# A change to a kernel

A Trainium2 kernel in raw Bass. Each change is traced through the code before it is run; then its result is given, and at the end why.

## The inputs

The reference program's inputs, by name, type and shape:

~~~text
x: float32 [6250, 128]
src: int32 [106250]
dst: int32 [106250]
edge_attr_20: float32 [106250, 20]
edge_weight: float32 [106250]
L0_gnn_W: float32 [128, 128]
L0_gnn_b: float32 [128]
L0_gnn_gamma: float32 [128]
L0_gnn_beta: float32 [128]
L1_gnn_W_in2f: float32 [128, 128]
L1_gnn_W_f1: float32 [128, 20]
L1_gnn_b_f1: float32 [128]
L1_gnn_W_f2: float32 [128, 128]
L1_gnn_b_f2: float32 [128]
L1_gnn_W_o1: float32 [128, 128]
L1_gnn_b_o1: float32 [128]
L1_gnn_W_o2: float32 [128, 128]
L1_gnn_b_o2: float32 [128]
L2_gnn_theta_w: float32 [4, 128, 128]
L2_gnn_theta_b: float32 [4, 128]
L2_gnn_phi_w: float32 [4, 128, 128]
L2_gnn_phi_b: float32 [4, 128]
L3_gnn_W1: float32 [128, 128]
L3_gnn_b1: float32 [128]
L3_gnn_W2: float32 [128, 128]
L3_gnn_b2: float32 [128]
~~~

## The kernel

This version passes the check below. Parts that the changes do not touch are left out, as marked.

~~~python
import concourse.bass as bass
from concourse import mybir
from contextlib import ExitStack
P = 128
N = 6250
E = 106250
F = 128
K_ATTR = 20
NT = -(-N // P)
N_PAD = NT * P
GROUP = 7
SIZES = [GROUP] * 6 + [5, 2]
STARTS = [sum(SIZES[:g]) for g in range(len(SIZES))]
NG = len(SIZES)
GN = GROUP * P
# ... lines 16 to 26 left out
ACCS = 4
# ... lines 28 to 32 left out
ALPHA = 0.01
SMU_S = 2.0 ** 0.5 * 2.5 * (1 - ALPHA)
SMU_G = (1 - ALPHA) / SMU_S
ROW_SUM = E_PAD
ROW_MAX = E_PAD + 1
LAYERS = 4
# ... lines 39 to 41 left out
def pieces(n, per):
    return [(t, min(per, n - t)) for t in range(0, n, per)]
def gnn_kernel(nc, x, src, dst, edge_attr, edge_weight, w0, b0, gamma, beta, w_in2f, w_f1, b_f1,
# ... lines 45 to 50 left out
    with ctx:
# ... lines 52 to 56 left out
        def sem(name, phase=True):
            s = ctx.enter_context(nc.semaphore(name))
            if phase:
                cleared.append(s)
            return s
        def wait(eng, s, value):
            if not isinstance(value, int) or value > 0:
                eng.wait_ge(s, value)
# ... lines 65 to 69 left out
        table = dram("table", (N_PAD, F))
# ... lines 71 to 75 left out
        acc_dram = [dram(f"acc{k}", (N_PAD + P, F)) for k in range(ACCS)]
        run_view = run_rows[0:E_PAD, :].rearrange("(p t) f -> p (t f)", t=T)
        fill_view = fill_rows[0:E_PAD, :].rearrange("(p t) f -> p (t f)", t=T)
        X = sb("X", [P, NT, F])
        TBL = sb("TBL", [P, NT, F])
        BASE = sb("BASE", [P, NT, F])
        HT = BASE[:, :, :].rearrange("p a b -> p (a b)")
        KEEP = sb("KEEP", [P, T])
        RESET = sb("RESET", [P, T])
# ... lines 85 to 98 left out
        WORK = sb("WORK", [P, 4 * HALF * F])
        RUN = WORK[:, 0:2 * HALF * F].rearrange("p (h t f) -> p h t f", h=2, t=HALF)
        FILL = WORK[:, 2 * HALF * F:].rearrange("p (h t f) -> p h t f", h=2, t=HALF)
        ACC = WORK[:, 0:2 * ACCS * GROUP * F].rearrange("p (s k t f) -> p s k t f", s=2, k=ACCS, t=GROUP)
# ... lines 103 to 128 left out
        NR = sb("NR", [P, 2, GROUP, F])
        FE = sb("FE", [P, 2, GROUP, F])
        FT = sb("FT", [P, 2, GN])
        raw = NR[:, :, :, :].rearrange("p a b f -> p (a b) f")
        stats = sb("stats", [P, 2 * NG, 6])
# ... lines 134 to 137 left out
        WO1 = sb("WO1", [P, F])
        WO2G = sb("WO2G", [P, F])
        WO2L = sb("WO2L", [P, F])
        WF2G = sb("WF2G", [P, F])
        WF2L = sb("WF2L", [P, F])
        WE = sb("WE", [P, LAYERS, 2 * F])
        W12 = sb("W12", [P, 2, F])
        cols = sb("cols", [P, 6])
        rowb = sb("rowb", [1, 4 + 2 * LAYERS, F])
        bias_o2 = sb("bias_o2", [P, F])
        bias_g = sb("bias_g", [P, 2, F])
        bias_e = sb("bias_e", [P, LAYERS, F])
# ... lines 150 to 156 left out
        GH = FT[:, :, 0:QUAD * P]
# ... lines 158 to 163 left out
        def gsl(g, first=0, n=None):
            a = STARTS[g] + first
            return slice(a, a + (SIZES[g] if n is None else n))
        def group_rows(ap, g):
            return ap[gsl(g).start * P:gsl(g).stop * P, :].rearrange("(t p) f -> p t f", p=P)
        def bank(i, n=1):
            return banks[i // 2][:, i % 2 * 512:(i % 2 + n) * 512]
        loads_s, loads_a, consts = sem("loads_s"), sem("loads_a"), sem("consts")
        order_v, order_p, order_a = sem("order_v"), sem("order_p"), sem("order_a")
        pe_done, cp_done = sem("pe_done"), sem("cp_done")
        blocks_ready, blocks_out = sem("blocks_ready"), sem("blocks_out")
        hot, counted = sem("hot"), sem("counted")
        ht_scaled, ht_turned, src_turned, src_sb = (sem(n) for n in ("ht_scaled", "ht_turned", "src_turned", "src_sb"))
        staged, reduced = sem("staged"), sem("reduced")
        stored = [sem(f"stored{i}") for i in range(2)]
        zeroed = [sem(f"zeroed{i}") for i in range(2)]
        rows_in = [sem(f"rows_in{i}") for i in range(2)]
        fill_in = [sem(f"fill_in{i}") for i in range(2)]
        attr_in = [sem(f"attr_in{i}") for i in range(2)]
        acc_in = [sem(f"acc_in{i}") for i in range(2)]
        spread, compared = sem("spread"), sem("compared")
        attr_turned, attr_sb = sem("attr_turned"), sem("attr_sb")
        hidden, gelu_done, filtered = sem("hidden"), sem("gelu_done"), sem("filtered")
        expanded, messaged = sem("expanded"), sem("messaged")
        summed, totalled = sem("summed"), sem("totalled")
        held = {e.engine: sem(f"held_{n}") for n, e in (("sp", nc.sync), ("pool", nc.gpsimd))}
        based, bn_ready, bn_root, bn_done = sem("based"), sem("bn_ready"), sem("bn_root"), sem("bn_done")
        rows_used, var_ready, std_ready = sem("rows_used"), sem("var_ready"), sem("std_ready")
        norm_ready, feat_ready = sem("norm_ready"), sem("feat_ready")
# ... lines 193 to 198 stand in the diff
        firsts = sem("firsts", phase=False)
        x_in = sem("x_in", phase=False)
        added = [sem(f"added{k}", phase=False) for k in range(ACCS)]
        class Total:
            gathers = 0
            rows = [0, 0]
            patches = 0
        total = Total()
        def clear():
            with nc.Block() as block:
                @block.sync
                def _(sp):
                    for s in cleared:
                        sp.sem_clear(s)
        class Steps:
            def __init__(self, eng, s):
                self.eng, self.s, self.n = eng, s, 0
            def did(self, ins):
                self.n += 1
                return ins.then_inc(self.s, 1)
            def join(self):
                wait(self.eng, self.s, self.n)
            def then(self, ins):
                self.did(ins)
                self.join()
        with nc.Block() as block:
            @block.gpsimd
            def _(pool):
                pool.memset(SRC[:, 0:T], 0).then_inc(consts, 1)
                pool.memset(DP[:, 1:T + 1], N).then_inc(consts, 1)
                pool.memset(DP[:, 0:1], -1).then_inc(consts, 1)
                pool.memset(WEIGHT[:], 0.0).then_inc(consts, 1)
                st = Steps(pool, order_p)
                st.did(pool.memset(ones[:], 1.0))
                st.did(pool.iota(iota_pi[:], [[1, 1]], base=0, channel_multiplier=1))
                st.did(pool.iota(iota_i[:], [[1, P]], base=0, channel_multiplier=0))
                st.join()
                pool.affine_select(out=ident[:], in_=ones[:], compare_op=ALU.is_equal, fill=0.0,
                                   base=0, pattern=[[-1, P]], channel_multiplier=1)
                pool.affine_select(out=lower[:], in_=ones[:], compare_op=ALU.is_ge, fill=0.0,
                                   base=0, pattern=[[-1, P]], channel_multiplier=1)
                pool.affine_select(out=upper[:], in_=ones[:], compare_op=ALU.is_ge, fill=0.0,
                                   base=0, pattern=[[1, P]], channel_multiplier=-1)
            @block.vector
            def _(dve):
                dve.memset(X[:, NT - 1, :], 0.0).then_inc(consts, 1)
                dve.memset(zeros[:], 0.0)
                dve.memset(neutral[:], -BIG)
                dve.memset(no_node[:], float(2 * N_PAD))
                dve.memset(ones_bf[:], 1.0)
                dve.memset(pick_one[:], 0.0)
                dve.memset(WB[:], 0.0)
                dve.memset(AT[:], 1.0)
            @block.sync
            def _(sp):
                n = 0
                def load(o, i, single=False):
                    nonlocal n
                    sp.dma_start(o, i, allow_slow_non_contiguous=single).then_inc(loads_s, 16)
                    n += 16
                sp.wait_ge(consts, 5)
                cut = FULL // 16 * 16
                for o, i in [(DP[:, 1:T + 1], dst), (SRC[:, 0:T], src), (WEIGHT[:, :], edge_weight)]:
                    load(o[0:cut, :], i[0:cut * T].rearrange("(p t) -> p t", t=T))
                    load(o[cut:FULL, :], i[cut * T:FULL * T].rearrange("(p t) -> p t", t=T))
                    load(o[FULL:FULL + 1, 0:REST], i[FULL * T:E].rearrange("(p t) -> p t", p=1))
                load(DP[1:FULL + 1, 0:1], dst[0:FULL * T].rearrange("(p t) -> p t", t=T)[:, T - 1:T], True)
                sp.dma_start(X[:, 0:NT - 1, :], x[0:(NT - 1) * P, :].rearrange("(t p) f -> p t f", p=P))\
                    .then_inc(x_in, 16)
                sp.dma_start(X[0:N - (NT - 1) * P, NT - 1, :], x[(NT - 1) * P:N, :]).then_inc(x_in, 16)
                sp.wait_ge(loads_s, n)
            @block.scalar
            def _(act):
# ... lines 272 to 276 left out
                for k, w in enumerate([w0, w_in2f, w_f2, w_o1, w_o2]):
# ... lines 278 to 283 left out
                for k, b in enumerate([b0, gamma, beta, b_f1, b_o1]):
                    load(cols[:, k:k + 1], b.rearrange("(p a) -> p a", a=1))
                for k, b in enumerate([b_f2, b_o2, b1, b2]):
# ... lines 287 to 290 left out
        clear()
        with nc.Block() as block:
            @block.tensor
            def _(pe):
                for k in range(NW):
                    wait(pe, cp_done, k - 3)
# ... lines 297 to 315 left out
            def _(act):
                for k in range(NW):
                    act.wait_ge(pe_done, k + 1)
                    p = bank(k % 4)[:, 0:F]
                    if k < 2:
                        last = act.copy(WT[:, k, :], p)
                    elif k in (2, 4):
                        g, lin = (WF2G, WF2L) if k == 2 else (WO2G, WO2L)
                        act.activation(g[:], p, ACT.Copy, scale=SMU_G)
                        last = act.activation(lin[:], p, ACT.Copy, scale=ALPHA)
                    elif k == 3:
                        last = act.copy(WO1[:], p)
                    else:
                        which, l = divmod(k - 5, LAYERS)
                        last = act.copy(WE[:, l, 0:F] if which == 0 else BASE[:, l, :], p)
                    last.then_inc(cp_done, 1)
                act.wait_ge(pe_done, NW + 1)
                act.copy(bias_o2[:], bank(4)[:, 0:F])
                act.copy(bias_g[:, :, :].rearrange("p a b -> p (a b)"), bank(4)[:, F:3 * F])
                act.copy(bias_e[:, :, :].rearrange("p a b -> p (a b)"), bank(5))
                act.wait_ge(pe_done, NW + 2)
                for j in range(QUAD):
                    act.copy(W1Q[:, j, :], bank(j)[0:KA, 0:F])
                    act.copy(W21Q[:, j, :], bank(4 + j)[0:KA, 0:F] if j > 1 else bank(j)[0:KA, F:2 * F])
                act.activation(cols[:, 5:6], cols[:, 4:5], ACT.Copy, scale=SMU_S)
            @block.gpsimd
            def _(pool):
                for j in range(QUAD):
                    pool.tensor_copy(WB[:, j, j * K_ATTR:(j + 1) * K_ATTR], wf1[:])
                    pool.tensor_copy(WB[:, j, KA - 1:KA], cols[:, 3:4])
                pool.memset(pick_one[:, KA - 1:KA], 1.0).then_inc(order_p, 1)
                pool.tensor_copy(first_dst[:], DP[:, 1:2])
                pool.affine_select(out=G[:, 0, :], in_=ones[:], compare_op=ALU.is_equal, fill=0.0,
                                   base=1, pattern=[[-1, P]], channel_multiplier=1)
                pool.affine_select(out=G[:, 1, :], in_=ones[:], compare_op=ALU.is_ge, fill=0.0,
                                   base=1 - P, pattern=[[-1, P]], channel_multiplier=1)
            @block.vector
            def _(dve):
                st = Steps(dve, order_v)
# ... lines 355 to 400 left out
        def node_stats(dve, st, g):
            s, n = g % 2, SIZES[g]
            for t in range(n):
                st.did(dve.bn_stats(stats[:, t, :], X[:, STARTS[g] + t, :]))
            st.join()
            wait(dve, feat_ready, g - 1)
            for t in range(n):
                st.did(dve.bn_aggr(mv[:, s, t, :], stats[:, t, :]))
            st.join()
            dve.tensor_single_scalar(norm[:, s, 0, 0:n], mv[:, s, 0:n, 1], EPS, ALU.add).then_inc(var_ready, 1)
        def node_scale(dve, st, g):
            s, n = g % 2, SIZES[g]
            dve.wait_ge(std_ready, g + 1)
            st.then(dve.reciprocal(norm[:, s, 1, 0:n], norm[:, s, 0, 0:n]))
            dve.scalar_tensor_tensor(norm[:, s, 2, 0:n], mv[:, s, 0:n, 0], -1.0, norm[:, s, 1, 0:n],
                                     ALU.mult, ALU.mult).then_inc(norm_ready, 1)
        def node_norm(act, g):
            s, n = g % 2, SIZES[g]
            act.wait_ge(var_ready, g + 1)
            act.activation(norm[:, s, 0, 0:n], norm[:, s, 0, 0:n], ACT.Sqrt).then_inc(std_ready, 1)
            act.wait_ge(norm_ready, g + 1)
            wait(act, turned, g - 1)
            for t in range(n):
                i = act.activation(FE[:, s, t, :], X[:, STARTS[g] + t, :], ACT.Relu,
                                   bias=norm[:, s, 2, t:t + 1], scale=norm[:, s, 1, t:t + 1])
            i.then_inc(feat_ready, 1)
        def turn_features(pe, g, b, source=None):
            for t in range(SIZES[g]):
                m = nc.tensor.transpose(bank(b + t // 4)[:, t % 4 * P:(t % 4 + 1) * P],
                                        FE[:, g % 2, t, :] if source is None else source(t), ident[:])
            return m
        def copy_turned(act, g, b):
            act.wait_ge(turned, g + 1)
            wait(act, projected, g - 1)
            for t, n in pieces(SIZES[g], 4):
                i = act.copy(FT[:, g % 2, t * P:(t + n) * P], bank(b + t // 4)[:, 0:n * P])
            i.then_inc(turned_sb, 1)
        def store_table(sp):
            for g in range(NG):
                sp.wait_ge(table_ready, g + 1)
                sp.dma_start(group_rows(table, g), TBL[:, gsl(g), :]).then_inc(table_out, 16)
        with nc.Block() as block:
            @block.vector
            def _(dve):
# ... lines 445 to 475 left out
                for g in range(NG):
                    dve.wait_ge(evicted, g + 1)
# ... lines 478 to 482 left out
                dve.tensor_single_scalar(bnp[:, 2:3], bnp[:, 1:2], EPS, ALU.add).then_inc(bn_ready, 1)
# ... lines 484 to 487 left out
                dve.tensor_tensor(bnp[:, 6:7], cols[:, 2:3], bnp[:, 5:6], ALU.subtract).then_inc(bn_done, 1)
# ... lines 489 to 500 left out
                dve.tensor_single_scalar(has, deg[:], 1.0, ALU.min).then_inc(order_v, 1)
# ... lines 502 to 505 left out
                for g in range(NG):
# ... lines 507 to 512 left out
                    i.then_inc(table_ready, 1)
# ... lines 514 to 529 left out
            def _(pe):
                def first_product(g):
                    pe.wait_ge(feat_ready, g + 1)
                    wait(pe, turned_sb, g)
                    turn_features(pe, g, 2).then_inc(turned, 1)
                    pe.wait_ge(turned_sb, g + 1)
                    wait(pe, evicted, g)
# ... lines 537 to 539 left out
                    m.then_inc(projected, 1)
# ... lines 541 to 552 left out
                for k in range(2 * TB):
                    which, b = divmod(k, TB)
                    w = min(P, T - b * P)
                    wait(pe, src_sb, k)
# ... lines 557 to 564 left out
                for g in range(NG):
                    pe.wait_ge(ht_scaled, g + 1)
                    wait(pe, table_ready, g - 1)
# ... lines 568 to 571 left out
            def _(act):
                for g in range(NG):
                    node_norm(act, g)
                    copy_turned(act, g, 2)
                    act.wait_ge(projected, g + 1)
# ... lines 577 to 579 left out
                    i.then_inc(evicted, 1)
                    if g > 0:
                        continue
                    for k in range(2 * TB):
# ... lines 584 to 586 left out
                        act.copy(srct[0:w, which, b, :], bank(1)[0:w, 0:P]).then_inc(src_sb, 1)
# ... lines 588 to 595 left out
                act.activation(tmpn[:, 6, :], deg[:], ACT.Sqrt, bias=ones[:, 0:1]).then_inc(order_a, 1)
            @block.gpsimd
            def _(pool):
                pool.wait_ge(blocks_ready, 1)
                pool.wait_ge(blocks_out, 32)
                for k, tiles in enumerate(splits):
                    for t in tiles:
                        pool.indirect_dma_start(BLK[:, t, :], None, dst_blocks,
                                                table_row(dst_blocks, idx_first[:, t:t + 1]))\
                            .then_inc(rows_landed[k], 16)
                    total.rows[k] += 16 * len(tiles)
            @block.sync
            def _(sp):
# ... lines 609 to 636 left out
                sp.wait_ge(table_out, 16 * NG)
        clear()
        def update(block, index, base, post, norm_x, weights, finish, before=None, scatter=False):
            before = before or {}
            on_v, on_a = finish
            def firsts_out(pool, g):
# ... lines 643 to 645 left out
                pool.wait_ge(table_ready, g + 1)
                for t in range(SIZES[g]):
                    k = STARTS[g] + t
                    pool.indirect_dma_start(fill_rows, table_row(fill_rows, idx_first[:, k:k + 1]),
                                            TBL[:, k, :], None).then_inc(firsts, 16)
            @block.gpsimd
            def _(pool):
                if "pool" in before:
                    before["pool"](pool)
                if index is not None:
                    for g in range(NG):
                        s = g % 2
                        wait(pool, rows_used, g - 1)
# ... lines 659 to 670 left out
            def _(dve):
# ... lines 672 to 674 left out
                def front(g):
                    s = g % 2
                    if index is not None:
                        dve.wait_ge(rows_landed[s], base[s] + 16 * sum(SIZES[s:g + 1:2]))
                        if not norm_x:
                            wait(dve, turned, g - 1)
                        post(dve, st, g, s).then_inc(rows_used, 1)
                        dve.wait_ge(rows_used, g + 1)
# ... lines 683 to 685 left out
                for g in range(NG + 1):
                    if g < NG:
                        front(g)
                    if g > 0 and on_v is not None:
                        dve.wait_ge(projected, g)
                        on_v(dve, g - 1)
            @block.scalar
            def _(act):
                if "act" in before:
                    before["act"](act)
                for g in range(NG + (1 if norm_x else 0)):
                    if norm_x and g < NG:
                        node_norm(act, g)
                    k = g - 1 if norm_x else g
                    if k >= 0:
                        copy_turned(act, k, 0)
                        if on_a is not None:
                            act.wait_ge(projected, k + 1)
                            on_a(act, k)
            @block.tensor
            def _(pe):
                if "pe" in before:
                    before["pe"](pe)
                for g in range(NG):
                    pe.wait_ge(feat_ready if norm_x else rows_used, g + 1)
                    wait(pe, turned_sb, g)
                    turn_features(pe, g, 0).then_inc(turned, 1)
                    pe.wait_ge(turned_sb, g + 1)
                    wait(pe, table_ready, g)
                    if on_v is not None and on_a is not None:
                        wait(pe, based, g)
                    for k, weight in enumerate(weights):
                        for t in range(SIZES[g]):
                            m = nc.tensor.matmul(bank(2 + 2 * k + t // 4)[:, t % 4 * F:(t % 4 + 1) * F],
                                                 FT[:, g % 2, t * P:(t + 1) * P], weight,
                                                 start=True, stop=True)
                    m.then_inc(projected, 1)
            @block.sync
            def _(sp):
                if "sp" in before:
                    before["sp"](sp)
                store_table(sp)
                sp.wait_ge(table_out, 16 * NG)
        def passing(maximum, times, pbase, leaders=False):
            base = total.gathers + times * (16 * T // RING)
            scale = RESET if maximum else KEEP
            op0, op1 = (ALU.add, ALU.max) if maximum else (ALU.mult, ALU.add)
            neutral_value = -BIG if maximum else 0.0
            def pool_part(pool):
                def body(it):
                    for j in range(UNROLL):
# ... lines 737 to 740 left out
                        pool.indirect_dma_start(G[:, s, :], None, table,
                                                table_row(table, stage[:, h, j % HALF:j % HALF + 1]))\
# ... lines 743 to 754 left out
            def act_part(act):
                def body(it):
                    for h in range(2):
                        wait(act, reduced, (it * 2 + h - 1) * HALF)
                        act.copy(stage[:, h, :], SRCF[:, ds(it * UNROLL + h * HALF, HALF)]).then_inc(staged, 1)
# ... lines 760 to 762 left out
            def dve_part(dve, st):
                st.then(dve.memset(RUN[:, 1, HALF - 1, :], neutral_value))
                def body(it):
                    for j in range(UNROLL):
                        h, k, s = j // HALF, j % HALF, j % RING
                        t = it * UNROLL + j
                        if k == 0:
                            wait(dve, stored[h], it * 16)
                        dve.wait_ge(landed[s], base + it * (16 * UNROLL // RING) + 16 * (j // RING + 1))
                        wait(dve, reduced, t)
                        hp, kp = (h, k - 1) if k else (1 - h, HALF - 1)
                        dve.scalar_tensor_tensor(RUN[:, h, k, :], RUN[:, hp, kp, :], scale[:, ds(t, 1)],
                                                 G[:, s, :], op0, op1).then_inc(reduced, 1)
                        if leaders:
                            q = j // QUAD
                            if j % QUAD == 0:
                                dve.wait_ge(spread, it * (UNROLL // QUAD) + q + 1)
                                wait(dve, compared, t - QUAD)
                            dve.scalar_tensor_tensor(FT[:, 0, j % (2 * QUAD) * P:(j % (2 * QUAD) + 1) * P]
                                                     if j % (2 * QUAD) < GROUP else NR[:, 0, 0, :],
# ... lines 783 to 788 left out
                st.then(dve.memset(carry_t[:, 0, :], neutral_value))
                dve.wait_ge(pe_done, 1)
                st.then(dve.tensor_tensor(carry_t[:, 0, 1:P], bank(0)[:, 0:P - 1],
                                          (CONT_R if maximum else CONT)[:, 1:P],
                                          ALU.add if maximum else ALU.mult))
# ... lines 794 to 798 left out
                if leaders:
                    trash = FILL[:, 0, 0:7, :].rearrange("p a b -> p (a b)")[:, 0:T]
                    st.then(dve.tensor_single_scalar(seg[:, 3:4], iota_p[:], float(N_PAD), ALU.add))
                    st.did(dve.tensor_single_scalar(SCAT[:], SCAT[:], 1.0, ALU.is_equal))
                    st.did(dve.tensor_scalar(trash, SRCF[:], seg[:, 3:4], None, ALU.subtract))
                    st.join()
                    st.then(dve.tensor_tensor(SCAT[:], SCAT[:], trash, ALU.mult))
                    st.then(dve.tensor_scalar(SCAT[:], SCAT[:], seg[:, 3:4], None, ALU.add))
            def pe_part(pe):
                def body(it):
                    for q in range(UNROLL // QUAD):
# ... lines 810 to 812 left out
                        wait(pe, compared, it * UNROLL + (q - 1) * QUAD)
# ... lines 814 to 847 left out
        def layer(maximum, index, post, norm_x, weights, finish, times=0, runs=1, leaders=False,
# ... lines 849 to 851 left out
            with nc.Block() as block:
                update(block, index, base, post, norm_x, weights, finish, before, scatter)
            clear()
            total.gathers += runs * (16 * T // RING)
            total.patches += runs * 32
            for s in range(2):
                total.rows[s] += runs * 16 * sum(SIZES[s::2])
        def post_gcn(bias):
            def post(dve, st, g, s):
                rows = NR[:, s, 0:SIZES[g], :]
                st.then(dve.tensor_tensor(rows, rows, TBL[:, gsl(g), :], ALU.add))
                st.then(dve.tensor_tensor(rows, rows, per_node(g), ALU.mult))
                if bias is None:
                    return dve.scalar_tensor_tensor(X[:, gsl(g), :], rows, 0.0, X[:, gsl(g), :],
                                                    ALU.max, ALU.add)
                return dve.tensor_tensor(FE[:, s, 0:SIZES[g], :], rows,
                                         bias_g[:, bias, :].unsqueeze(1).to_broadcast([P, SIZES[g], F]), ALU.add)
# ... lines 869 to 877 stand in the diff
            i.then_inc(table_ready, 1)
        def gcn_rows(dve, g):
            for t, n, ps in products(g):
# ... lines 881 to 894 stand in the diff
        layer(False, idx_sum, post_gcn(None), True, [WT[:, 1, :]], (None, plain_rows), leaders=True,
              scatter=True)
        QI = UNROLL // QUAD
        attr_view = attr_pad.rearrange("(p t) k -> p (t k)", t=T)
        with nc.Block() as block:
            @block.gpsimd
            def _(pool):
                pool.indirect_dma_start(HX[:, 2 * QUAD - 1, :], None, table,
                                        bass.IndirectOffsetOnAxis(first_dst[:].bitcast(u32), 0))\
                    .then_inc(patched, 16)
                def body(it):
                    for j in range(UNROLL):
                        h, a = j // HALF, j % ACCS
                        if j % HALF == 0:
                            hold(pool, staged, it * 2 + h + 1)
                        n = it * (16 * UNROLL // ACCS) + 16 * (j // ACCS)
                        hold(pool, added[a], n)
                        if j % QUAD == 0:
                            hold(pool, totalled, it * QI + j // QUAD + 1)
                        pool.indirect_dma_start(
                            acc_dram[a],
                            bass.IndirectOffsetOnAxis(stage[:, h, j % HALF:j % HALF + 1].bitcast(u32), 0),
                            TOT[:, j // QUAD % 2, a * F:(a + 1) * F], None, compute_op=ALU.add).then_inc(added[a], 16)
# ... lines 918 to 920 left out
                for a in range(ACCS):
                    pool.wait_ge(added[a], 16 * (T // ACCS))
            @block.sync
            def _(sp):
                def body(it):
                    for h in range(2):
                        c = it * 2 + h
                        hold(sp, attr_turned, (c - 1) * CQ)
                        sp.dma_start(AT[:, h, :, 0:KA - 1],
                                     attr_view[:, ds(c * HALF * K_ATTR, HALF * K_ATTR)]
                                     .rearrange("p (q k) -> p q k", q=CQ)).then_inc(attr_in[h], 16)
                        hold(sp, spread, (c - 1) * CQ)
                        sp.dma_start(SROW[:, h, :], src_rows[:, ds(c * HALF * P, HALF * P)])\
                            .then_inc(rows_in[h], 16)
                        hold(sp, expanded, (c - 1) * HALF)
                        sp.dma_start(FILL[:, h, :, :].rearrange("p t f -> p (t f)"),
                                     fill_view[:, ds(c * HALF * F, HALF * F)]).then_inc(fill_in[h], 16)
                body(0)
                with sp.Fori(1, ITERS) as it:
                    body(it)
            @block.tensor
            def _(pe):
                def turn(it, q):
# ... lines 944 to 947 left out
                    wait(pe, attr_sb, n)
                    nc.tensor.transpose(bank(0)[0:KA, 0:P], AT[:, h, k, :], ident[:])\
                        .then_inc(attr_turned, 1)
                def spread_src(it, q):
# ... lines 952 to 955 left out
                    wait(pe, compared, (n - 1) * QUAD)
                    nc.tensor.matmul(bank(6 + q % 2), ones_bf[:], SROW[:, h, k * QUAD * P:(k + 1) * QUAD * P],
                                     start=True, stop=True).then_inc(spread, 1)
                def hide(it, q):
                    n = it * QI + q
                    pe.wait_ge(attr_sb, n + 1)
                    wait(pe, gelu_done, n - 1)
# ... lines 963 to 965 left out
                    m.then_inc(hidden, 1)
                def filters(it, q):
                    n = it * QI + q
                    pe.wait_ge(gelu_done, n + 1)
                    wait(pe, messaged, (n - 1) * QUAD)
# ... lines 971 to 975 left out
                def sum_same(it, q):
# ... lines 977 to 979 left out
                    wait(pe, totalled, n)
# ... lines 981 to 1008 left out
            def _(act):
                def copy_attr(it, q):
                    n = it * QI + q
                    act.wait_ge(attr_turned, n + 1)
                    wait(act, filtered, n - 3)
                    act.copy(ATT[:, q % 4, :], bank(0)[0:KA, 0:P]).then_inc(attr_sb, 1)
                def gelu(it, q):
                    n = it * QI + q
                    act.wait_ge(hidden, n + 1)
                    wait(act, filtered, n - 1)
                    act.activation(GH[:, q % 2, :], bank(2 + q % 2), ACT.Gelu, scale=SMU_S)\
                        .then_inc(gelu_done, 1)
                def copy_totals(it, q):
                    n = it * QI + q
                    act.wait_ge(summed, n + 1)
                    for a in range(ACCS):
                        wait(act, added[a], (n - 1) * 16)
                    act.copy(TOT[:, q % 2, :], bank(1)).then_inc(totalled, 1)
                def body(it, first=False, last=False):
                    for q in range(QI):
                        if q % CQ == 0:
                            h = q // CQ
                            for a in range(ACCS):
                                wait(act, added[a], (it * 2 + h - 1) * (16 * HALF // ACCS))
                            act.copy(stage[:, h, :], SCAT[:, ds(it * UNROLL + h * HALF, HALF)])\
# ... lines 1034 to 1052 left out
            def _(dve):
                dve.wait_ge(patched, total.patches + 16)
                def expand(it, q):
                    n = it * QI + q
                    h = q // CQ % 2
                    for j in range(QUAD):
# ... lines 1059 to 1061 left out
                        wait(dve, messaged, t - 2 * QUAD + 1)
                        wait(dve, expanded, t)
                        dve.scalar_tensor_tensor(HX[:, s, :], HX[:, s - 1 if s else 2 * QUAD - 1, :],
                                                 KEEP[:, ds(t, 1)], FILL[:, h, k, :], ALU.mult, ALU.add)\
                            .then_inc(expanded, 1)
                        if j == 0:
                            dve.wait_ge(spread, n + 1)
                            wait(dve, summed, n - 3)
# ... lines 1070 to 1072 left out
                def message(it, q):
                    n = it * QI + q
                    dve.wait_ge(filtered, n + 1)
                    wait(dve, summed, n - 1)
                    dve.wait_ge(expanded, (n + 1) * QUAD)
                    for j in range(QUAD):
                        dve.scalar_tensor_tensor(MSG[:, q % 2, j, :],
                                                 bank(4 + q % 2)[:, j * F:(j + 1) * F],
                                                 WEIGHT[:, ds(n * QUAD + j, 1)], HX[:, q % 2 * QUAD + j, :],
                                                 ALU.mult, ALU.mult).then_inc(messaged, 1)
                def body(it, last=False):
                    for q in range(QI):
                        if not last or q + 1 < QI:
                            expand(it, q + 1)
                        message(it, q)
                expand(0, 0)
                body(0)
                with dve.Fori(1, ITERS - 1) as it:
                    body(it)
# ... lines 1092 to 1163 stand in the diff
                st.then(dve.tensor_tensor(rows, rows, BASE[:, gsl(g), :], ALU.add))
                if onto_x:
                    return dve.scalar_tensor_tensor(X[:, gsl(g), :], rows, 0.0, X[:, gsl(g), :],
                                                    ALU.max, ALU.add)
                return dve.tensor_single_scalar(FE[:, s, 0:SIZES[g], :], rows, 0.0, ALU.max)
# ... lines 1169 to 1176 stand in the diff
                  [WE_flat[:, ds((2 * l + 2 + k) * F, F)] for k in range(2)],
                  edgeconv_rows(bias_flat[:, ds((l + 1) * F, F)]), times=l, runs=LAYERS - 1)
        layer(True, idx_max, post_edgeconv(True), True, [W12[:, 0, :]], (gcn_rows, None))
        layer(False, idx_sum, post_gcn(0), False, [W12[:, 1, :]], (gcn_rows, None))
        last = passing(False, 0, total.patches)
        base = list(total.rows)
        with nc.Block() as block:
            @block.gpsimd
            def _(pool):
                last["pool"](pool)
                for g in range(NG):
                    s = g % 2
                    wait(pool, rows_used, g - 1)
                    for t in range(SIZES[g]):
                        k = STARTS[g] + t
                        pool.indirect_dma_start(NR[:, s, t, :], None, run_rows,
                                                table_row(run_rows, idx_sum[:, k:k + 1]))\
                            .then_inc(rows_landed[s], 16)
            @block.vector
            def _(dve):
                st = Steps(dve, order_v)
                last["dve"](dve, st)
                for g in range(NG):
                    s = g % 2
                    rows = NR[:, s, 0:SIZES[g], :]
                    dve.wait_ge(rows_landed[s], base[s] + 16 * sum(SIZES[s:g + 1:2]))
                    st.then(dve.tensor_tensor(rows, rows, TBL[:, gsl(g), :], ALU.add))
                    st.then(dve.tensor_tensor(rows, rows, per_node(g), ALU.mult))
                    st.then(dve.tensor_tensor(rows, rows, bias_g[:, 1, :].unsqueeze(1)
                                              .to_broadcast([P, SIZES[g], F]), ALU.add))
                    dve.tensor_tensor(X[:, gsl(g), :], X[:, gsl(g), :], rows, ALU.add).then_inc(rows_used, 1)
            @block.scalar
            def _(act):
                last["act"](act)
            @block.tensor
            def _(pe):
                last["pe"](pe)
            @block.sync
            def _(sp):
                last["sp"](sp)
                for g in range(NG):
                    sp.wait_ge(rows_used, g + 1)
                    a, b = gsl(g).start, min(gsl(g).stop, N // P)
                    sp.dma_start(out[a * P:b * P, :].rearrange("(t p) f -> p t f", p=P), X[:, a:b, :])\
                        .then_inc(table_out, 16)
                sp.dma_start(out[N // P * P:N, :], X[0:N % P, NT - 1, :]).then_inc(table_out, 16)
                sp.wait_ge(table_out, 16 * (NG + 1))
# ... lines 1224 to 1240 left out
~~~

## The check

Each version is built for the chip and then run in the instruction-level simulator with its race detector on. The run must end, and the outputs must be finite and agree with the reference within bounds. A version can fail by a data race, a semaphore race, a deadlock, NaN or inf, wrong values, a read of memory that it has not written, or a refusal by the build. The simulator fills memory that was never written with NaN and refuses most reads of bytes that still belong to an earlier tile.

## Change 1, to the kernel above

~~~diff
--- before.py
+++ after.py
@@ -193,6 +193,7 @@
         turned, turned_sb = sem("turned"), sem("turned_sb")
         projected, table_ready, evicted = sem("projected"), sem("table_ready"), sem("evicted")
         table_out = sem("table_out")
+        agg_turned, agg_sb, agg_projected = sem("agg_turned"), sem("agg_sb"), sem("agg_projected")
         landed = [sem(f"landed{i}", phase=False) for i in range(RING)]
         rows_landed = [sem(f"rows_landed{i}", phase=False) for i in range(2)]
         patched = sem("patched", phase=False)
@@ -869,9 +870,9 @@
             return post
         def per_node(g):
             return dinv[:, gsl(g)].unsqueeze(2).to_broadcast([P, SIZES[g], F])
-        def products(g, k=0):
+        def products(g, b=2):
             for t, n in pieces(SIZES[g], 4):
-                yield t, n, bank(2 + 2 * k + t // 4)[:, 0:n * F].rearrange("p (t f) -> p t f", f=F)
+                yield t, n, bank(b + t // 4)[:, 0:n * F].rearrange("p (t f) -> p t f", f=F)
         def plain_rows(act, g):
             for t, n, ps in products(g):
                 i = act.copy(TBL[:, gsl(g, t, n), :], ps)
@@ -881,14 +882,14 @@
                 i = dve.tensor_tensor(TBL[:, gsl(g, t, n), :], ps,
                                       dinv[:, gsl(g, t, n)].unsqueeze(2).to_broadcast([P, n, F]), ALU.mult)
             i.then_inc(table_ready, 1)
-        def edgeconv_rows(bias):
+        def edgeconv_rows(bias, theta_bank=2, phi_bank=4):
             def on_v(dve, g):
-                for t, n, ps in products(g, 1):
+                for t, n, ps in products(g, phi_bank):
                     i = dve.tensor_tensor(BASE[:, gsl(g, t, n), :], ps,
                                           bias.unsqueeze(1).to_broadcast([P, n, F]), ALU.add)
                 i.then_inc(based, 1)
             def on_a(act, g):
-                for t, n, ps in products(g, 0):
+                for t, n, ps in products(g, theta_bank):
                     i = act.copy(TBL[:, gsl(g, t, n), :], ps)
                 i.then_inc(table_ready, 1)
             return on_v, on_a
@@ -1092,72 +1093,6 @@
                 body(ITERS - 1, last=True)
         clear()
         total.patches += 16
-        with nc.Block() as block:
-            @block.sync
-            def _(sp):
-                for g in range(NG):
-                    s = g % 2
-                    wait(sp, rows_used, g - 1)
-                    for k in range(ACCS):
-                        sp.dma_start(ACC[:, s, k, 0:SIZES[g], :], group_rows(acc_dram[k], g))\
-                            .then_inc(acc_in[s], 16)
-            @block.vector
-            def _(dve):
-                st = Steps(dve, order_v)
-                for g in range(NG + 1):
-                    if g < NG:
-                        s = g % 2
-                        acc = [ACC[:, s, k, 0:SIZES[g], :] for k in range(ACCS)]
-                        dve.wait_ge(acc_in[s], 16 * ACCS * (g // 2 + 1))
-                        st.did(dve.tensor_tensor(acc[0], acc[0], acc[1], ALU.add))
-                        st.did(dve.tensor_tensor(acc[2], acc[2], acc[3], ALU.add))
-                        st.join()
-                        wait(dve, projected, g - 1)
-                        dve.tensor_tensor(FE[:, s, 0:SIZES[g], :], acc[0], acc[2], ALU.add)\
-                            .then_inc(rows_used, 1)
-                    if g > 0:
-                        dve.wait_ge(projected, g)
-                        for t, n in pieces(SIZES[g - 1], 4):
-                            k = gsl(g - 1, t, n)
-                            st.did(dve.tensor_tensor(X[:, k, :], X[:, k, :],
-                                                     bank(4 + t // 4)[:, 0:n * F].rearrange("p (t f) -> p t f", f=F),
-                                                     ALU.add))
-                        st.join()
-                        x_g = X[:, gsl(g - 1), :]
-                        dve.tensor_tensor(x_g, x_g, bias_o2[:, :].unsqueeze(1).to_broadcast([P, SIZES[g - 1], F]),
-                                          ALU.add).then_inc(evicted, 1)
-            @block.tensor
-            def _(pe):
-                for g in range(NG):
-                    s = g % 2
-                    pe.wait_ge(rows_used, g + 1)
-                    wait(pe, turned_sb, g)
-                    turn_features(pe, g, 0).then_inc(turned, 1)
-                    pe.wait_ge(turned_sb, g + 1)
-                    wait(pe, gelu_done, g)
-                    for t, n in pieces(SIZES[g], 4):
-                        m = nc.tensor.matmul(bank(2 + t // 4)[:, 0:n * P], WO1[:], FT[:, s, t * P:(t + n) * P],
-                                             start=True, stop=True)
-                    m.then_inc(hidden, 1)
-                    pe.wait_ge(gelu_done, g + 1)
-                    wait(pe, evicted, g)
-                    for t in range(SIZES[g]):
-                        o = bank(4 + t // 4)[:, t % 4 * F:(t % 4 + 1) * F]
-                        nc.tensor.matmul(o, NR[:, s, t, :], WO2G[:], start=True, stop=False)
-                        m = nc.tensor.matmul(o, FE[:, s, t, :], WO2L[:], start=False, stop=True)
-                    m.then_inc(projected, 1)
-            @block.scalar
-            def _(act):
-                for g in range(NG):
-                    s = g % 2
-                    copy_turned(act, g, 0)
-                    act.wait_ge(hidden, g + 1)
-                    for t, n in pieces(SIZES[g], 4):
-                        ps = bank(2 + t // 4)[:, 0:n * P].rearrange("p (t f) -> p t f", f=P)
-                        act.activation(NR[:, s, t:t + n, :], ps, ACT.Gelu, bias=cols[:, 5:6], scale=SMU_S)
-                        i = act.activation(FE[:, s, t:t + n, :], ps, ACT.Identity, bias=cols[:, 4:5])
-                    i.then_inc(gelu_done, 1)
-        clear()
         def post_edgeconv(onto_x):
             def post(dve, st, g, s):
                 rows = NR[:, s, 0:SIZES[g], :]
@@ -1169,8 +1104,111 @@
             return post
         WE_flat = WE[:, :, :].rearrange("p l f -> p (l f)")
         bias_flat = bias_e[:, :, :].rearrange("p l f -> p (l f)")
+        on_v, on_a = edgeconv_rows(bias_e[:, 0, :], 6, 0)
         with nc.Block() as block:
-            update(block, None, None, None, True, [WE[:, 0, 0:F], WE[:, 0, F:2 * F]], edgeconv_rows(bias_e[:, 0, :]))
+            @block.sync
+            def _(sp):
+                def table_rows(g):
+                    sp.wait_ge(table_ready, g + 1)
+                    sp.dma_start(group_rows(table, g), TBL[:, gsl(g), :]).then_inc(table_out, 16)
+                for g in range(NG):
+                    s = g % 2
+                    wait(sp, agg_projected, g - 1)
+                    for k in range(ACCS):
+                        sp.dma_start(ACC[:, s, k, 0:SIZES[g], :], group_rows(acc_dram[k], g))\
+                            .then_inc(acc_in[s], 16)
+                    if g >= 4:
+                        table_rows(g - 4)
+                for g in range(NG - 4, NG):
+                    table_rows(g)
+                sp.wait_ge(table_out, 16 * NG)
+            @block.vector
+            def _(dve):
+                st = Steps(dve, order_v)
+                def sums(g):
+                    acc = [ACC[:, g % 2, k, 0:SIZES[g], :] for k in range(ACCS)]
+                    dve.wait_ge(acc_in[g % 2], 16 * ACCS * (g // 2 + 1))
+                    st.did(dve.tensor_tensor(acc[0], acc[0], acc[1], ALU.add))
+                    st.did(dve.tensor_tensor(acc[2], acc[2], acc[3], ALU.add))
+                    st.join()
+                    dve.tensor_tensor(acc[0], acc[0], acc[2], ALU.add).then_inc(rows_used, 1)
+                sums(0)
+                for g in range(NG + 1):
+                    if g < NG:
+                        if g + 1 < NG:
+                            sums(g + 1)
+                        dve.wait_ge(agg_projected, g + 1)
+                        for t, n, ps in products(g, 4):
+                            k = gsl(g, t, n)
+                            i = dve.tensor_tensor(X[:, k, :], X[:, k, :], ps, ALU.add)
+                            i.then_inc(evicted, 1) if t + n == SIZES[g] else st.did(i)
+                        st.join()
+                        dve.wait_ge(evicted, g + 1)
+                        x_g = X[:, gsl(g), :]
+                        st.then(dve.tensor_tensor(x_g, x_g, bias_o2[:, :].unsqueeze(1)
+                                                  .to_broadcast([P, SIZES[g], F]), ALU.add))
+                        node_stats(dve, st, g)
+                        node_scale(dve, st, g)
+                    if g > 0:
+                        dve.wait_ge(projected, g)
+                        on_v(dve, g - 1)
+            @block.tensor
+            def _(pe):
+                for g in range(NG + 1):
+                    s = g % 2
+                    if g < NG:
+                        pe.wait_ge(rows_used, g + 1)
+                        wait(pe, based, g - 1)
+                        turn_features(pe, g, 0, lambda t: ACC[:, s, 0, t, :]).then_inc(agg_turned, 1)
+                        pe.wait_ge(agg_sb, g + 1)
+                        wait(pe, gelu_done, g)
+                        for t, n in pieces(SIZES[g], 4):
+                            m = nc.tensor.matmul(bank(2 + t // 4)[:, 0:n * P], WO1[:],
+                                                 ACC[:, s, 1, t:t + n, :].rearrange("p t f -> p (t f)"),
+                                                 start=True, stop=True)
+                        m.then_inc(hidden, 1)
+                    if g > 0:
+                        pe.wait_ge(feat_ready, g)
+                        wait(pe, table_ready, g - 1)
+                        turn_features(pe, g - 1, 6).then_inc(turned, 1)
+                    if g < NG:
+                        pe.wait_ge(gelu_done, g + 1)
+                        wait(pe, evicted, g)
+                        for t in range(SIZES[g]):
+                            o = bank(4 + t // 4)[:, t % 4 * F:(t % 4 + 1) * F]
+                            nc.tensor.matmul(o, ACC[:, s, 2, t, :], WO2G[:], start=True, stop=False)
+                            m = nc.tensor.matmul(o, ACC[:, s, 3, t, :], WO2L[:], start=False, stop=True)
+                        m.then_inc(agg_projected, 1)
+                    if g > 0:
+                        pe.wait_ge(turned_sb, g)
+                        for k, b in enumerate((6, 0)):
+                            for t in range(SIZES[g - 1]):
+                                m = nc.tensor.matmul(bank(b + t // 4)[:, t % 4 * F:(t % 4 + 1) * F],
+                                                     FT[:, (g - 1) % 2, t * P:(t + 1) * P],
+                                                     WE[:, 0, k * F:(k + 1) * F], start=True, stop=True)
+                        m.then_inc(projected, 1)
+            @block.scalar
+            def _(act):
+                for g in range(NG + 1):
+                    s = g % 2
+                    if g < NG:
+                        act.wait_ge(agg_turned, g + 1)
+                        for t, n in pieces(SIZES[g], 4):
+                            i = act.copy(ACC[:, s, 1, t:t + n, :].rearrange("p t f -> p (t f)"),
+                                         bank(t // 4)[:, 0:n * P])
+                        i.then_inc(agg_sb, 1)
+                        act.wait_ge(hidden, g + 1)
+                        for t, n in pieces(SIZES[g], 4):
+                            ps = bank(2 + t // 4)[:, 0:n * P].rearrange("p (t f) -> p t f", f=P)
+                            act.activation(ACC[:, s, 2, t:t + n, :], ps, ACT.Gelu, bias=cols[:, 5:6], scale=SMU_S)
+                            i = act.activation(ACC[:, s, 3, t:t + n, :], ps, ACT.Identity, bias=cols[:, 4:5])
+                        i.then_inc(gelu_done, 1)
+                    if g > 0:
+                        copy_turned(act, g - 1, 6)
+                        act.wait_ge(projected, g)
+                        on_a(act, g - 1)
+                    if g < NG:
+                        node_norm(act, g)
         clear()
         with nc.Fori(0, LAYERS - 1) as l:
             layer(True, idx_max, post_edgeconv(False), False,
~~~

### Trace

1. The diff, hunk by hunk.
 - Semaphores `agg_turned, agg_sb, agg_projected` are added through `sem`, so `clear()` resets them.
 - `products(g, b=2)` now takes a bank number. `plain_rows` and `gcn_rows` keep bank 2.
 - `edgeconv_rows` gets `theta_bank=2, phi_bank=4`, matching the old `2 + 2 * k`.
 - The separate aggregation block and its `clear()` go.
 - One merged block replaces it and the following `update`. It uses ACC slots 0 to 3, banks 0-1 (aggregate transposes, later phi), 2-3 (hidden), 4-5 (output product) and 6-7 (feature transposes, later theta).

2. Bank helpers. For the unchanged callers `edgeconv_rows(bias_flat...)`, phi is bank 4 and theta bank 2, as `bank(2 + 2 * k + t // 4)` in `update` writes them. In the new block, `edgeconv_rows(bias_e[:, 0, :], 6, 0)` reads theta from 6 and phi from 0. The PE writes `enumerate((6, 0))` with `WE[:, 0, k * F:(k + 1) * F]`, so k=0 goes to bank 6 and k=1 to bank 0. The halves agree with the removed weight list.

3. ACC slots: does ACT overwrite slots 1, 2 or 3 while DVE still sums? `sums` joins after the first two adds, then the third add increments `rows_used`. PE waits `rows_used >= g+1`, transposes slot 0, and increments `agg_turned`; only then does ACT write slot 1. Slots 2 and 3 are written after `hidden`, later still. PE reads slot 1 after `agg_sb`, and slots 2 and 3 after `gelu_done >= g+1`. Every byte has a writer before its reader.

4. ACC reload. SP at group g waits `agg_projected >= g-1`, so group g-2, the last user of that half, has had its final product. For g=2 this is value 1, for g=7 value 6. `acc_in[s]` reaches 64 per use of the half. Group g+2's DMAs are issued only after `agg_projected` g+1, which follows DVE's wait for group g, so no later increment can fill an earlier count.

5. X and statistics. For g=0, of 7 tiles, the first piece is `st.did` and the second increments `evicted`. DVE joins `order_v` and waits `evicted >= 1` before the bias add, and `st.then` joins that before `bn_stats`. For g=7, of 2 tiles, the only piece increments `evicted`. PE waits `evicted >= g` before overwriting banks 4-5, so the reads of group g-1 are over. `node_stats` waits `feat_ready >= g-1` before reusing `mv` and `norm` of parity s.

6. Deadlock: can the engines wait in a ring? For a middle g=3, DVE runs sums(4), then waits `agg_projected >= 4`. PE at trip 3 needs `rows_used` 4 (DVE trip 2), `based` 2 (DVE trip 2), `agg_sb` 4 (ACT trip 3, after `node_norm(2)`, which needs only DVE trip 2), `feat_ready` 3 (ACT trip 2), and `evicted` 3 (DVE trip 2). ACT then needs `turned` 3 and `projected` 3, both PE trip 3. PE's `turned_sb` 3 comes from ACT before ACT's wait on `projected`. DVE `node_scale(3)` needs `std_ready` 4, the end of ACT trip 3. All chains go backwards. SP for sums(4) needs only `agg_projected` 3, with `table_ready` 1 only after that load. No ring appears.

7. Banks 6-7. At trip g, PE waits `table_ready >= g-1` before the transposes of group g-1, so theta of group g-2 has been copied out. At trip 8 that is `table_ready >= 7`, group 6. This wait is under `if g > 0`, so the last trip has it too. Theta then overwrites bank 6 after `turned_sb >= g`, when ACT has copied the transposes. Closed on every trip.

8. Banks 0-1, ordinary trips. Phi of group g-2 is written in trip g-1 and read by `on_v(dve, g - 2)` in DVE trip g-1, which increments `based` to g-1. PE trip g starts with `wait(pe, based, g - 1)`, so the transposes of aggregate g come after that read. Phi of group g-1 is written at the end of trip g, after `agg_sb >= g+1`. For g=2 the value is 1, for g=7 it is 6.

9. Banks 0-1, last trip, g=8=NG. The wait on `based` stands inside `if g < NG`, so it is not issued. What orders the phi product of group 7 into bank 0 after DVE's reads of phi of group 6? The last value of `based` that PE waited for is 6, covering groups 0 to 5. Phi of group 6 was written at the end of PE trip 7, and its reader is `on_v(dve, 6)` at the end of DVE trip 7. In trip 8, PE waits only for `feat_ready >= 8`, `table_ready >= 7` and `turned_sb >= 8`.

10. Do those waits imply `on_v(6)` indirectly? `feat_ready` 8 comes from ACT's `node_norm(7)`, which needs `var_ready` 8 and `norm_ready` 8. DVE issues both in `node_stats` and `node_scale` of trip 7, and these stand before `dve.wait_ge(projected, g)` and `on_v(dve, g - 1)`. `table_ready` 7 is ACT's copy from banks 6-7 and has no link to DVE's phi read. `turned_sb` 8 needs `turned` 8 and `projected` 6, both from PE. No wait on ACT or PE mentions `based` 7. The chain therefore reaches DVE only before the read in question.

11. The overlap is real. Group 7 has 2 tiles and PE writes bank 0 columns 0:256 on all 128 partitions. `on_v(6)` for 5 tiles reads bank 0 columns 0:512 and bank 1 columns 0:128. Same bank, same bytes, PE write against DVE read. The Trainium skill (PSUM page) says TensorE and VectorE on one bank and quadrant must be kept apart by a semaphore, since the hardware does not arbitrate. In time, DVE may well finish first, as ACT's Relu, seven-bank-step work on PE and a copy lie between, but nothing makes it do so.

12. Remaining places. TBL rows are stored after `table_ready`; the final SP wait is 16*8=128. FE parity reuse is guarded by `turned >= g-1`; FT by `projected >= g-1`. Operands are legal: PE reads SBUF and writes PSUM, ACT and DVE read PSUM with one PSUM input per instruction.

13. Weighing: slots, reloads, arithmetic and progress close. The one open access is phi of group 7 into bank 0 against the DVE read of group 6, unordered by the missing `based` wait in the last trip. A detector that follows semaphore order should report it on any schedule; one that sees only actual overlap might let it by. The forecast is a data race in PSUM.

Verdict before the run: it fails with a data race (chance of passing: 7 in 100).

### Result

The version failed with a data race.

~~~text
PsumBankConflict: PSUM bank conflict (core 0): PE WRITE(bank0) and the earlier DVE READ(bank0) both use PSUM bank 0, partitions 0-31, and nothing orders them: the earlier instruction is DVE instruction #4774 and engine PE is only synchronized with DVE instructions through #4773.
Prior Instruction I-6570 : DVE TensorTensor wait:S[projected]>=7 out=[dt.float32@BASE_set+5376:[[6272, 128], [1, 512]]] in=[dt.float32@bank0_set:[[1024, 128], [1, 512]], dt.float32@bias_e_set:[[512, 128], [0, 4], [1, 128]]] op=AluOpType.add 
Current Instruction I-6950 :  PE Matmult out=[dt.float32@bank0_set:[[1024, 128], [1, 128]]] in=[dt.float32@WE_set+128:[[1024, 128], [1, 128]], dt.float32@FT_set+896:[[1792, 128], [1, 128]]] start_tensor_calc=True stop_tensor_calc=True tile_size=(128, 128) tile_position=(0, 0) 
~~~

## Trying a fix

Step 9 found this. The prior instruction is `on_v(dve, 6)`: `BASE_set+5376` is tile 42, bank 0. The current one, with `WE_set+128` and `FT_set+896`, is group 7's phi product. It needs `based >= 7`; waiting there leaves the last transposes, in banks 6-7, free.

~~~diff
--- before.py
+++ after.py
@@ -1182,4 +1182,5 @@
                     if g > 0:
                         pe.wait_ge(turned_sb, g)
+                        wait(pe, based, g - 1)
                         for k, b in enumerate((6, 0)):
                             for t in range(SIZES[g - 1]):
~~~

At g=8 the new wait asks for 7, which `on_v(dve, 6)` supplies after `projected` 7 from PE trip 7, so no ring forms. At earlier trips the first wait has already met the same count. Phi spans banks 0 and 1, and both reads precede the increment. The aggregate copies there are covered by `agg_sb` 8. The remaining risk is a second fault hidden behind this stop, since the run never reached the later layers. Chance of passing: 91 in 100.

The patched version passed the check.

The run confirms the forecast: no second fault was hidden, and the later layers passed too; the patched version was not run on a chip. The patch cures the fault. Only the last trip gains order: phi and theta of group 7 wait for `on_v(dve, 6)`, though theta, in bank 6, did not need it. Group 7 has two tiles, so its transposes, which the try puts in banks 6-7, use bank 6 alone. On earlier trips the line asks for nothing new. The rest of the merged block stands, and the code shows no other place to mend.

## Why change 1 failed

The rule that decides the case is on the PSUM page of the Trainium skill: two engines on one bank and quadrant need a semaphore between them, since the hardware does not arbitrate. Before the change, the removed call to `update` had the PE wait with `wait(pe, based, g)` before every pair of products, and it had no extra PE trip that could skip the wait.

A chip lacks the order too. An actual overlap would raise the collision error or spoil the read; whether the timing gives one was not run.

The trace in hindsight. The forecast was right, for the right cause. Steps 9 and 10 decided it: the skipped `based` wait, then the proof that the other waits reach DVE only before the phi read.

Step 8 is false as worded: "after `agg_sb >= g+1`. For g=2 the value is 1, for g=7 it is 6"; `agg_sb` is 3 and 8 there, while 1 and 6 are the values of the `based` wait. Its conclusion for the ordinary trips holds.

Step 6 is not exact where it says that `node_norm(2)` "needs only DVE trip 2": it also waits for `turned` 1, from PE trip 1. That wait goes backwards too, so no ring forms.

Step 11's "DVE may well finish first" was a guess about timing, and its "seven-bank-step work on PE" matches nothing in the code: between the Relu and the copy the PE makes two transposes into bank 6. The failing run settles step 13's doubt about the detector: it reported missing order.

To carry over. When a software-pipelined loop gets an extra drain trip, look at each wait placed under the main-trip condition. Where it guards a PSUM bank or a buffer that the drain trip still uses, the drain trip needs that order too, from its own wait or from another that implies it.
